# A change to a kernel

A Trainium2 kernel in raw Bass. Each change is traced through the code before it is run; then its result is given, and at the end why.

## The inputs

From the reference program:

~~~python
kernel_name = 'mk_decoder_postln_d1_seqx_r4_8b5b1a'
~~~

The reference program's inputs, by name, type and shape:

~~~text
x: float32 [16, 256, 256]
ctx_768: float32 [16, 256, 192]
L0_attn_mu_k: float32 [256]
L0_attn_mu_v: float32 [256]
L0_attn_mu_r: float32 [256]
L0_attn_Wk: float32 [256, 256]
L0_attn_Wv: float32 [256, 256]
L0_attn_Wr: float32 [256, 256]
L0_attn_W_out: float32 [256, 256]
L0_attn_w: float32 [256]
L0_attn_u: float32 [256]
L0_xattn_Wq: float32 [256, 256]
L0_xattn_bq: float32 [256]
L0_xattn_Wk: float32 [192, 256]
L0_xattn_bk: float32 [256]
L0_xattn_Wv: float32 [192, 256]
L0_xattn_bv: float32 [256]
L0_xattn_Wo: float32 [256, 256]
L0_xattn_bo: float32 [256]
L0_ffn_w_gate: float32 [16, 256]
L0_ffn_w1_e: float32 [16, 128, 256]
L0_ffn_w3_e: float32 [16, 128, 256]
L0_ffn_w2_e: float32 [16, 256, 128]
L0_ffn_w1_s: float32 [256, 256]
L0_ffn_w3_s: float32 [256, 256]
L0_ffn_w2_s: float32 [256, 256]
~~~

## The kernel

This version passes the check below. Parts that the changes do not touch are left out, as marked.

~~~python
from contextlib import ExitStack
import numpy as np
import concourse.bass as bass
from concourse import mybir
F32 = mybir.dt.float32
F32R = mybir.dt.float32r
ACT = mybir.ActivationFunctionType
ALU = mybir.AluOpType
AX = mybir.AxisListType
P = 128
L, TOK, D = 16, 256, 256
CKV = 192
CP = CKV // 2
NT = TOK // P
ND = D // P
HEADS, HD = 16, 16
HG = P // HD
E, F = 16, 128
GROUPS, TOPG, TOPK = 4, 2, 4
EG = E // GROUPS
BLK = E + 2
SCALE = float(HD) ** -0.5
CLAMP = 10000.0
EPS = 1e-5
HB = 2 * HD
QUAD = 4
RING = 6
PAIRS = L * HEADS // 2
class Event:
    def __init__(self, sem, per):
        self.sem, self.per = sem, per
    def at(self, l, k=None):
        return l * self.per + (self.per if k is None else k)
ROUTER_SIGNALS = [0, 6, 15, 17]
SELECTED = 14
PLANNED = 14
class Epoch:
    def __init__(self, k, first, steps, pair):
        self.k, self.first, self.steps, self.pair = k, first, steps, pair
        self.last = first + steps - 1
        self.blocks = NT * TOPK * steps + E
        self.pairs = self.blocks // 2
        self.cap = steps * TOK + P
        self.fill = steps * NT + 1
        self.dump = E * self.cap
EPOCHS = [Epoch(0, 0, 9, 0), Epoch(1, 9, 6, 44)]
DENSE = L - 1
ROUTED = sum(e.pairs for e in EPOCHS)
UNITS = ROUTED + E
EPOCH_OF = [e for e in EPOCHS for _ in range(e.steps)]
PAIR_EPOCH = [e for e in EPOCHS for _ in range(e.pairs)]
PLANS = {e.last + 2: e for e in EPOCHS}
# ... lines 53 to 60 stand in the diff
SPARE = DENSE * TOK * TOPK
LAST_T = {TAIL: 0, TAIL + 1: 1, TAIL + 2: 2, TAIL + 4: 3, TAIL + 5: 4, TAIL + 9: 5, TAIL + 10: 6, TAIL + 11: 8}
LAST_NORM = TAIL + 3
LAST_ROUTER = {TAIL + 6: 0, TAIL + 7: 1, TAIL + 8: 2}
LAST_COUNT, LAST_TURN, LAST_TABLES = TAIL + 1, TAIL + 5, TAIL + 6
LAST_PLAN = {TAIL + 2: 0, TAIL + 3: 1, TAIL + 4: 2}
FIRST = TAIL - START
LOADED = [START + EPOCHS[0].pairs + 6 + 7 * j // 4 for j in range(NT * EPOCHS[0].steps)]
LOADED += [START + ROUTED + 5 + j for j in range(NT * EPOCHS[1].steps)]
LOAD_AT = {u: j for j, u in enumerate(LOADED)}
COMBINED = [u + 2 for u in LOADED]
HALF_AT = {u: j for j, u in enumerate(COMBINED)}
WIDE = NT * EPOCHS[0].steps
WIDE_AT = {COMBINED[j] - 1: j for j in range(WIDE, NT * DENSE)}
RSQRT_AT = {COMBINED[NT * l + 1] + 2: l for l in range(DENSE)}
NORM_AT = {COMBINED[NT * (l + LATE)] + 1: l for l in range(DENSE - LATE)}
STORE_AT = {COMBINED[NT * (l + LATE)] + 2: l for l in range(DENSE - LATE)}
SUMMED = START + UNITS + 4
END = max(COMBINED[-1] + 2, SUMMED) + 1
VECS = ["mu_k", "mu_v", "mu_r", "w", "u", "bq", "bk"]
def decoder_layer(nc, x, xT, ctxT, vecs, rows, wproj, wctx, wo, w1, w3, w2, wg, ident, sel, sel2, picks, below, out):
    Xs = [nc.dram_tensor(f"Xs{e.k}", (e.dump + P, ROW), F32).ap() for e in EPOCHS]
    Yt = nc.dram_tensor("Yt", (SPARE, D), F32).ap()
    Base = nc.dram_tensor("Base", (L, P, NT, D), F32).ap()
    with ExitStack() as ctx:
        def sb(name, shape, dt=F32):
            return ctx.enter_context(nc.sbuf_tensor(name, shape, dt))
        def bank(name):
            return ctx.enter_context(nc.psum_tensor(name, [P, 512], F32))
        def sem(name):
            return ctx.enter_context(nc.semaphore(name))
        def event(name, per=1):
            return Event(sem(name), per)
        Wp = sb("Wp", [P, 5, ND, D])
        WK, WV, WR, WOUT, WQ = range(5)
        Wo = sb("Wo", [P, ND, D])
        Wc = sb("Wc", [CP, 2, 2, D])
        W13 = sb("W13", [P, ND, BLK, 2, F])
        W2 = sb("W2", [P, BLK, D])
        Wg = sb("Wg", [P, ND, E])
        idn = sb("idn", [P, P])
        selh = sb("selh", [HEADS, ND, P])
        lower = sb("lower", [P, E, E])
        ahead = sb("ahead", [P, P])
        heads_of = sb("heads_of", [P, P // HD])
        mask = sb("mask", [P, 2])
        ones = sb("ones", [P, P])
        numb = sb("numb", [P, 2 * E])
        index = sb("index", [P, 1])
        vec = sb("vec", [P, len(VECS), ND])
        bo_row = sb("bo_row", [P, D])
        decay = sb("decay", [P, ND])
# ... lines 113 to 121 left out
        cT = sb("cT", [CP, 2, 2, TOK])
# ... lines 123 to 187 left out
        four = ctx.enter_context(nc.psum_tensor("four", [P, 4, 512], F32))
# ... lines 189 to 192 left out
        def score_banks(n):
            return four[:, 2:4] if n < QUADS and n % 2 else bS
# ... lines 195 to 215 left out
        s_ctx = [sem("s_ctx0"), sem("s_ctx1")]
# ... lines 217 to 237 left out
        d_z1 = event("d_z1")
# ... lines 239 to 244 left out
        p_k = event("p_k")
# ... lines 246 to 292 left out
        p_xb = event("p_xb")
        a_xb = event("a_xb")
# ... lines 295 to 314 left out
        STEPS = range(-2, L)
        TAILS = range(TAIL, END)
        def gu_bank(i):
            return bT if i >= FIRST and i % 2 else bY
        def x_bank(i):
            return bM if i > FIRST and i % 2 else bC
        def late(i):
            return i + 1 >= FIRST
        def hid(i):
            return Sc[:, 0, 0, i % 2].rearrange("p (b f) -> p b f", b=2) if i >= FIRST else hidb[:, :, :]
# ... lines 325 to 328 left out
        def plan_bank(e):
            return bM if e.last + 3 < L else bO
        def slot_done(k):
            return p_slot.at(k - FIRST)
        @block.sync
        def _(sp):
# ... lines 335 to 343 left out
            def load_context(l):
                if l >= 2:
                    sp.wait_ge(p_v.sem, p_v.at(l - 2))
                sp.dma_start(cT[:, l % 2], ctxT[l].rearrange("(j p) t -> p j t", p=CP)).then_inc(s_ctx[l % 2], 16)
# ... lines 348 to 352 left out
            sp.dma_start(Wc[:, :, :, :], wctx.rearrange("w (j p) d -> p w j d", p=CP)).then_inc(s_att, 16)
# ... lines 354 to 411 left out
            def slot(s, g):
                a, b, t, u = s + 1, s + 2, s - 1, slot_of(s, g)
                i = u - START
# ... lines 415 to 418 left out
                if 0 <= a < L and 0 <= b < L and g == 4:
                    if s + 3 < L:
                        load_turned(s + 3)
                    load_context(b)
                if 0 <= a < L and 0 <= b < L and g == 5:
# ... lines 424 to 429 left out
                if 0 <= t < L and g == 7:
                    sp.wait_ge(d_acc.sem, d_acc.at(t))
                    sp.dma_start(Base[t], stg[:, :, :]).then_inc(s_base, 16)
            def tail(u):
                i = u - START
                if i == FIRST:
# ... lines 436 to 448 left out
            sp.dma_start(out[DENSE].rearrange("(t p) d -> p t d", p=P), stg[:, :, :]).then_inc(s_last, 16)
            for l in range(DENSE - LATE, DENSE):
                store(l)
            for p in range(OUTS):
                sp.wait_ge(s_out[p], 16 * ((DENSE + OUTS - 1 - p) // OUTS))
            sp.wait_ge(s_last, 16)
        @block.tensor
        def _(pe):
            mm = pe.matmul
            def proj(dst, w, src, n):
                for m in range(ND):
                    for j in range(n):
                        last = mm(dst[:, m, :], w[:, j, m * P:(m + 1) * P], src[:, j, :], start=(j == 0), stop=(j == n - 1))
                return last
            def token_proj(dst, w, src, n):
                for t in range(NT):
                    for j in range(n):
                        last = mm(dst[:, t, :], src[:, j, t * P:(t + 1) * P], w[:, j, :], start=(j == 0), stop=(j == n - 1))
                return last
            def turn(dst, src):
                for j in range(ND):
                    for t in range(NT):
                        last = pe.transpose(dst[:, j, t * P:(t + 1) * P], src[:, t, j * P:(j + 1) * P], idn[:, :])
                return last
            M, N = cols(bM), cols(bU)
            def first_part(s, n):
                if n == 0:
                    if s == 0:
                        pe.wait_ge(s_wk, 16)
                    else:
                        pe.wait_ge(a_q.sem, a_q.at(s - 1))
                    pe.wait_ge(g_mix.sem, g_mix.at(s, 1))
                    proj(M, Wp[:, WK], mix[:, 0], ND).then_inc(p_kvr.sem, 1)
                elif n == 1:
                    if s == 0:
                        pe.wait_ge(s_att, 32)
                    pe.wait_ge(g_mix.sem, g_mix.at(s, 2))
                    pe.wait_ge(a_ek.sem, a_ek.at(s))
                    proj(M, Wp[:, WV], mix[:, 1], ND).then_inc(p_kvr.sem, 1)
                elif n == 2:
                    pe.wait_ge(g_mix.sem, g_mix.at(s, 3))
                    pe.wait_ge(d_ekv.sem, d_ekv.at(s))
                    proj(M, Wp[:, WR], mix[:, 2], ND).then_inc(p_kvr.sem, 1)
            def context_v(s):
                if s >= 2:
                    pe.wait_ge(d_slots.sem, d_slots.at(s - 2))
                if s + 1 < L:
                    pe.wait_ge(a_thr.sem, a_thr.at(s + 1))
                if s in PLANS:
                    pe.wait_ge(d_plan.sem, d_plan.at(PLANS[s].k, 1))
                for t in range(NT):
                    for j in range(2):
                        last = mm(M[:, t, :], cT[:, s % 2, j, t * P:(t + 1) * P], Wc[:, 1, j, :], start=(j == 0), stop=(j == 1))
                last.then_inc(p_v.sem, 1)
            def project_out(s):
                if s:
# ... lines 505 to 517 stand in the diff
                pe.wait_ge(d_x1.sem, d_x1.at(s))
                pe.wait_ge(a_k.sem, a_k.at(s))
                if s - 1 in PLANS:
                    pe.wait_ge(d_rows.sem, d_rows.at(PLANS[s - 1].k))
                turn(M, x1).then_inc(p_x1T.sem, 1)
            def project_q(s):
                pe.wait_ge(a_x1T.sem, a_x1T.at(s))
                proj(M, Wp[:, WQ], x1T, ND).then_inc(p_q.sem, 1)
            def t_chunk(s, n):
                if n == 0:
                    if s:
                        pe.wait_ge(d_acc.sem, d_acc.at(s - 1))
                    pe.wait_ge(d_rr.sem, d_rr.at(s))
                    for t in range(NT):
                        last = pe.transpose(bU[0:HEADS, t * P:(t + 1) * P], rr[:, t], idn[:, :])
                    last.then_inc(p_rT.sem, 1)
                elif n == 1:
                    pe.wait_ge(a_rT.sem, a_rT.at(s))
                    pe.wait_ge(s_selh, 1)
                    for i in range(ND):
                        last = mm(N[:, i, :], selh[:, i, :], rT[:, :], start=True, stop=True)
                    last.then_inc(p_R.sem, 1)
                elif n == 2:
                    pe.wait_ge(d_ao.sem, d_ao.at(s))
                    if s == 0:
                        pe.wait_ge(s_wo, 16)
                    token_proj(N, Wo, ao, ND).then_inc(p_wo.sem, 1)
                elif n == 3:
                    pe.wait_ge(d_x2.sem, d_x2.at(s))
                    turn(N, x2[:, s % 2]).then_inc(p_x2T.sem, 1)
                elif n == 4:
                    pe.wait_ge(a_x2T.sem, a_x2T.at(s))
                    for t in range(NT):
                        for j in range(ND):
                            last = mm(bU[:, t * E:(t + 1) * E], x2T[:, j, t * P:(t + 1) * P], Wg[:, j, :], start=(j == 0), stop=(j == ND - 1))
                    last.then_inc(p_gate.sem, 1)
                elif n in (5, 6):
                    c = n - 5
                    if s == 0:
                        pe.wait_ge(s_ffn, 16 * 5)
                    if c:
                        pe.wait_ge(d_sh2.sem, d_sh2.at(s, 1))
                    else:
                        pe.wait_ge(a_gate.sem, a_gate.at(s))
                    for w in range(2):
                        for j in range(ND):
                            last = mm(N[:, w, :], W13[:, j, c, w, :], x2T[:, j, :], start=(j == 0), stop=(j == ND - 1))
                    last.then_inc(p_sg.sem, 1)
                elif n == 7:
                    if s == 0:
                        pe.wait_ge(s_small, 1)
                    if s + 3 < L:
                        pe.wait_ge(a_thr.sem, a_thr.at(s + 3))
                    elif s + 2 < L:
                        pe.wait_ge(a_q.sem, a_q.at(s + 2))
                    elif s + 1 < L:
# ... lines 574 to 578 left out
                    mm(bM[:, 0:E], ahead[:, :], picked[:, 0, :], start=True, stop=fresh)
                    if not fresh:
                        mm(bM[:, 0:E], ones[:, :], taken[:, s % 2, :], start=False, stop=True)
                    mm(bM[:, E:2 * E], ahead[:, :], picked[:, 1, :], start=True, stop=False)
                    last = mm(bM[:, E:2 * E], ones[:, :], picked[:, 0, :], start=False, stop=fresh)
                    if not fresh:
                        last = mm(bM[:, E:2 * E], ones[:, :], taken[:, s % 2, :], start=False, stop=True)
                    last.then_inc(p_pos.sem, 1)
                elif n == 8:
                    pe.wait_ge(d_sh2.sem, d_sh2.at(s, 2))
                    for t in range(NT):
                        for c in range(2):
                            last = mm(N[:, t, :], stg[:, c, t * P:(t + 1) * P], W2[:, c, :], start=(c == 0), stop=(c == 1))
                    last.then_inc(p_sy.sem, 1)
            def fold_bv():
# ... lines 594 to 600 left out
                for i in range(ND):
                    last = mm(N[:, 1, :], Sc[:, 1, 1, 0, i * P:(i + 1) * P], Wo[:, i, :], start=(i == 0), stop=(i == ND - 1))
                last.then_inc(p_bv.sem, 1)
            def count(e):
                pe.wait_ge(d_slots.sem, d_slots.at(e.last))
                if e.last + 3 < L:
                    pe.wait_ge(a_thr.sem, a_thr.at(e.last + 3))
                else:
                    pe.wait_ge(a_o.sem, a_o.at(L - 1))
                mm(plan_bank(e)[:, 0:E], ones[:, :], taken[:, (e.last + 1) % 2, :], start=True, stop=True).then_inc(p_cnt.sem, 1)
            def turn_plan(e):
                if e.last + 3 < L:
# ... lines 613 to 617 left out
            def score(n, m, t):
                s, g = divmod(n, HEADS // 2)
                r, j, odd = HB * (2 * (g % 2) + m), g // 4, g // 2 % 2
                return mm(cut(n)[:, m, t, :], QT[r:r + HB, s % 2, odd, j, t * P:(t + 1) * P], KT[r:r + HB, s % 2, j, :], start=True, stop=True)
            def scores(n):
                s, g = divmod(n, HEADS // 2)
                if n < QUADS and g % 2:
# ... lines 625 to 630 left out
                for t in range(NT):
                    for k in (n, n + 1) if n < QUADS else (n,):
                        for m in range(2):
                            last = score(k, m, t)
                last.then_inc(p_s.sem, 2 if n < QUADS else 1)
# ... lines 636 to 641 left out
            def values(q):
# ... lines 643 to 648 left out
                for k in range(NT):
                    for c in range(QUAD):
                        v = Vs[:, k, QUAD * i + c].rearrange("p b f -> p (b f)")[:, m * HD:m * HD + HB]
                        last = mm(cols(bO)[HB * c:HB * (c + 1), i, :], v, PT[:, (QUAD * q + c) % RING, k, :],
                                  start=(m == 0 and k == 0), stop=(m == 1 and k == NT - 1))
                last.then_inc(p_av.sem, 1)
            def turn_rows(i):
                pe.wait_ge(s_xb[i % XBUFS], 32 * (i // XBUFS + 1))
                if i == 0:
                    pe.wait_ge(d_clip.sem, d_clip.at(QUADS - 1))
                if i == FIRST + 1:
                    pe.wait_ge(a_v.sem, a_v.at(L - 1))
                    pe.wait_ge(d_slots.sem, d_slots.at(DENSE - 1))
                elif i > FIRST:
# ... lines 663 to 665 left out
                if 2 <= i <= FIRST:
# ... lines 667 to 671 left out
                if i <= FIRST:
                    last.then_inc(p_xb.sem, 1)
                return last
            def gate_up(i, w):
                if i < ROUTED:
                    pe.wait_ge(a_xb.sem, a_xb.at(i))
                if i == FIRST + 1:
                    pe.wait_ge(a_pt.sem, a_pt.at(2 * PAIRS - 1))
                elif i > FIRST:
# ... lines 681 to 683 left out
                for b in range(2):
                    for j in range(ND):
                        if i < ROUTED:
                            wj = W13[:, j].rearrange("p c n f -> p (c n f)")
                            last = mm(cols(gu_bank(i))[:, b, :], xbT[:, i % 2, j, b, :], wj[:, bass.ds(w[b], 2 * F)], start=(j == 0), stop=(j == ND - 1))
                        else:
                            wj = W13[:, j, 2 + i - ROUTED].rearrange("p n f -> p (n f)")
                            last = mm(cols(gu_bank(i))[:, b, :], x2T[:, j, b * P:(b + 1) * P], wj, start=(j == 0), stop=(j == ND - 1))
                if i < FIRST:
                    last.then_inc(p_gu.sem, 1)
                return last
            def turn_hidden(i):
                dst = bC
                pe.wait_ge(d_t2.sem, d_t2.at(i))
                if late(i):
                    dst = bS[:, 0]
                    if late(i - 1):
                        pe.wait_ge(a_h.sem, a_h.at(i - 1))
                    else:
                        pe.wait_ge(d_clip.sem, d_clip.at(PAIRS - 1))
                else:
                    if i:
                        pe.wait_ge(a_y.sem, a_y.at(i - 1))
                    if i + 1 < ROUTED:
                        pe.wait_ge(a_xb.sem, a_xb.at(i + 1))
                for b in range(2):
                    last = pe.transpose(dst[:, b * P:(b + 1) * P], hid(i)[:, b, :], idn[:, :])
                if not late(i):
                    last.then_inc(p_h.sem, 1)
                return last
            def down(i, w):
                pe.wait_ge(a_h.sem, a_h.at(i))
                w2f = W2[:, :, :].rearrange("p c d -> p (c d)")
                if i == ROUTED:
                    pe.wait_ge(d_cols.sem, d_cols.at(1))
                    pe.wait_ge(d_rows.sem, d_rows.at(1))
                    pe.wait_ge(d_acc.sem, d_acc.at(DENSE))
                if late(i - 1) and i < ROUTED:
                    pe.wait_ge(a_y.sem, a_y.at(i - 1))
                for b in range(2):
                    if i >= ROUTED:
                        last = mm((bO, bU)[b][:, 0:D], turned(i)[:, b, :], W2[:, 2 + i - ROUTED, :], start=(i == ROUTED), stop=(i == UNITS - 1))
                    elif late(i):
                        last = mm(bS[:, 1, b * D:(b + 1) * D], turned(i)[:, b, :], w2f[:, bass.ds(w[b], D)], start=True, stop=True)
                    else:
                        last = mm(cols(bC)[:, b, :], turned(i)[:, b, :], w2f[:, bass.ds(w[b], D)], start=True, stop=True)
                if not late(i):
                    last.then_inc(p_y.sem, 1)
                return last
            weights = {}
            def load_weights(i, b):
                if i < ROUTED:
                    if b == 0:
                        pe.wait_ge(d_rows.sem, d_rows.at(PAIR_EPOCH[i].k))
                    weights.setdefault(i, []).append(pe.value_load(w_of[0:1, 2 * i + b:2 * i + b + 1], min_val=2 * 2 * F, max_val=(BLK - 1) * 2 * F))
            def slot(s, g):
                n, a, b, t = 8 * s + g, s + 1, s + 2, s - 1
                i = slot_of(s, g) - START
# ... lines 742 to 747 stand in the diff
                    count(PLANS[s])
                if s == -1 and g == 0:
                    fold_bv()
                if T and g == 1:
                    t_chunk(t, 1)
# ... lines 753 to 763 stand in the diff
                    first_part(b, 2)
                if 0 <= i - 1 < ROUTED:
                    turn_hidden(i - 1)
                if 0 <= i < ROUTED:
                    if i == 0:
                        load_weights(0, 0)
                        load_weights(0, 1)
                    gate_up(i, weights[i])
                    load_weights(i + 1, 0)
                if 0 <= i - 1 < ROUTED:
                    down(i - 1, weights.pop(i - 1))
                if 0 <= i < ROUTED:
                    load_weights(i + 1, 1)
                if g % 2 == 0 and 0 <= n - 2 < PAIRS:
                    values(n // 2 - 1)
                if T and g == 0:
                    t_chunk(t, 0)
                if heads:
                    turn_probs(n, 1)
                if 0 <= s < L and g == 0:
                    context_v(s)
                if A and g == 1:
                    project_out(a)
                if T and g == 3:
                    t_chunk(t, 3)
                if s in PLANS and g == 3:
# ... lines 790 to 797 stand in the diff
                    t_chunk(t, 6)
                if T and g == 7:
                    t_chunk(t, 7)
                    t_chunk(t, 8)
                if 0 <= i + 1 < ROUTED:
                    turn_rows(i + 1)
            def tail(u):
                i = u - START
                if i == FIRST:
                    turn_rows(i + 1)
                if i < UNITS:
                    last = gate_up(i, weights.get(i))
                load_weights(i + 1, 0)
                if i + 2 < ROUTED:
                    last = turn_rows(i + 2)
                if late(i - 2) and i - 2 < UNITS:
                    last = turn_hidden(i - 2)
                if late(i - 4):
                    last = down(i - 4, weights.pop(i - 4, None))
                last.then_inc(p_slot.sem, 1)
                load_weights(i + 1, 1)
                if u == TAIL:
                    values(PAIRS // 2 - 1)
                if u in LAST_T:
                    t_chunk(DENSE, LAST_T[u])
                if u == LAST_COUNT:
                    count(EPOCHS[1])
                if u == LAST_TURN:
                    turn_plan(EPOCHS[1])
            pe.wait_ge(s_zero, 1)
            for s in STEPS:
                for g in range(8):
                    slot(s, g)
            for u in range(TAIL, SUMMED):
                tail(u)
        @block.scalar
        def _(act):
            fn = act.activation
            M = bM[:, :]
            def flat(t):
                return t.rearrange("p a b -> p (a b)")
            act.wait_ge(s_vec, 16)
            fn(ew[:, :], vec[:, 3, :], ACT.Exp).then_inc(s_ew, 1)
            fn(eu[:, :], vec[:, 4, :], ACT.Exp)
            act.wait_ge(s_ew, 1)
            fn(decay[:, :], ew[:, :], ACT.Exp, scale=-1.0).then_inc(s_decay, 1)
            act.wait_ge(s_qb, 1)
            def exp_k(s):
                act.wait_ge(p_kvr.sem, p_kvr.at(s, 1))
                if s:
                    act.wait_ge(g_state.sem, g_state.at(s - 1))
                fn(flat(ek), M, ACT.Exp).then_inc(a_ek.sem, 1)
            def tanh_r(s):
# ... lines 851 to 853 left out
                fn(flat(thr), M, ACT.Tanh, scale=0.5).then_inc(a_thr.sem, 1)
            def copy_k(s):
                act.wait_ge(p_k.sem, p_k.at(s))
# ... lines 857 to 861 left out
            def copy_v(s):
# ... lines 863 to 865 left out
                for t in range(NT):
                    v = M[:, t * D:(t + 1) * D].rearrange("p (i c m f) -> p i c m f", i=ND, m=2, c=QUAD)
# ... lines 868 to 871 left out
            def copy_x1(s):
                act.wait_ge(p_x1T.sem, p_x1T.at(s))
                fn(flat(x1T), M, ACT.Copy).then_inc(a_x1T.sem, 1)
# ... lines 875 to 900 left out
            def t_chunk(s, n):
                if n == 0:
                    act.wait_ge(p_rT.sem, p_rT.at(s))
                    fn(rT[:, :], bU[0:HEADS, 0:TOK], ACT.Copy).then_inc(a_rT.sem, 1)
                elif n == 3:
                    act.wait_ge(p_x2T.sem, p_x2T.at(s))
                    fn(flat(x2T[:, :, :]), bU[:, :], ACT.Copy).then_inc(a_x2T.sem, 1)
                elif n == 4:
                    act.wait_ge(p_gate.sem, p_gate.at(s))
                    fn(gth[:, :], bU[:, 0:NT * E], ACT.Tanh, scale=0.5).then_inc(a_gate.sem, 1)
                elif n in (5, 6):
                    c = n - 5
                    act.wait_ge(p_sg.sem, p_sg.at(s, c + 1))
                    if s:
                        act.wait_ge(s_base, 16 * s)
                    fn(stg[:, c, :], bU[:, 0:TOK], ACT.Tanh, scale=0.5).then_inc(a_stg.sem, 1)
            def copy_rows(i):
                if i > FIRST:
                    act.wait_ge(p_slot.sem, slot_done(max(i - 2, FIRST)))
# ... lines 920 to 923 left out
                if i == FIRST + 1:
# ... lines 925 to 928 left out
            def tanh_gate(i):
                if i >= FIRST:
# ... lines 931 to 946 left out
            def copy_y(i):
                if late(i):
                    act.wait_ge(p_slot.sem, slot_done(i + 4))
                    if not late(i - 1):
                        act.wait_ge(p_av.sem, p_av.at(4 * L - 1))
# ... lines 952 to 967 left out
            def slot(s, g):
                n, a, b, t = 8 * s + g, s + 1, s + 2, s - 1
                i = slot_of(s, g) - START
                heads, A, B, T = 0 <= n < PAIRS, 0 <= a < L, 0 <= b < L, 0 <= t < L
# ... lines 972 to 975 left out
                if A and g == 3:
                    copy_k(a)
                if A and g == 4:
                    copy_x1(a)
                if A and g == 5:
# ... lines 981 to 995 left out
                if T and g == 0:
                    copy_out(t)
                    t_chunk(t, 0)
                if 0 <= s < L and g == 0:
                    copy_v(s)
                if T and g == 3:
                    t_chunk(t, 3)
                if T and g == 4:
                    t_chunk(t, 4)
                if T and g == 5:
                    t_chunk(t, 5)
                if B and g == 5:
                    exp_k(b)
                if T and g == 6:
                    t_chunk(t, 6)
            def tail(u):
                i = u - START
                if i == FIRST:
                    copy_rows(i)
                else:
                    if i == FIRST + 1:
# ... lines 1017 to 1025 left out
                if u == TAIL:
                    copy_out(DENSE)
                if u in LAST_T:
                    t_chunk(DENSE, LAST_T[u])
# ... lines 1030 to 1036 left out
            for l in range(DENSE - LATE, DENSE):
                norm_out(l)
        @block.vector
        def _(dve):
            stt, tt, ts = dve.scalar_tensor_tensor, dve.tensor_tensor, dve.tensor_scalar
            M = cols(bM)
# ... lines 1043 to 1093 left out
            def weigh_k(s):
# ... lines 1095 to 1098 left out
                tt(ekv, ek, M, ALU.mult).then_inc(d_ekv.sem, 1)
# ... lines 1100 to 1103 left out
            def finish_wkv(s):
                dve.wait_ge(a_thr.sem, a_thr.at(s))
                dve.wait_ge(g_den.sem, g_den.at(s))
                stt(flat(num), flat(thr), 1.0, flat(num), ALU.add, ALU.mult).then_inc(d_num.sem, 1)
                dve.wait_ge(d_rden.sem, d_rden.at(s))
                dve.wait_ge(d_num.sem, d_num.at(s))
                tt(num, num, den, ALU.mult).then_inc(d_wkv.sem, 1)
            def add_x(s):
                dve.wait_ge(p_wout.sem, p_wout.at(s))
                dve.wait_ge(s_x, 16 * (s + 1))
                stt(x1[:, :, :], M, 0.5, x1[:, :, :], ALU.mult, ALU.add).then_inc(d_z1.sem, 1)
                dve.wait_ge(d_z1.sem, d_z1.at(s))
# ... lines 1116 to 1125 left out
            def t_chunk(s, n):
                if n == 0:
                    dve.wait_ge(a_exp.sem, a_exp.at(HEADS * (s + 1) - 1))
                    dve.reciprocal(rr[:, :, :], rs[:, s % 2]).then_inc(d_rr.sem, 1)
                elif n == 1:
                    dve.wait_ge(p_R.sem, p_R.at(s))
                    dve.wait_ge(a_o.sem, a_o.at(s))
                    tt(ao[:, :, :], ao[:, :, :], cols(bU), ALU.mult).then_inc(d_ao.sem, 1)
                elif n == 2:
                    dve.wait_ge(p_wo.sem, p_wo.at(s))
                    dve.wait_ge(g_x1b.sem, g_x1b.at(s))
                    if s >= 2:
                        dve.wait_ge(s_sent[s % 2], 16 * NT * TOPK * (s // 2))
                        dve.wait_ge(d_acc.sem, d_acc.at(s - 2))
                    tt(x2[:, s % 2, :, 0:D], x1b[:, s % 2], cols(bU), ALU.add).then_inc(d_z2.sem, 1)
            def router(s, part):
# ... lines 1142 to 1186 left out
                elif s == DENSE:
# ... lines 1188 to 1220 left out
            def hidden(i):
# ... lines 1222 to 1225 left out
                if i == FIRST:
                    dve.wait_ge(p_t.sem, p_t.at(2 * PAIRS - 1))
                elif i > FIRST:
# ... lines 1229 to 1240 left out
            def sum_dense():
                dve.wait_ge(p_slot.sem, slot_done(UNITS + 3))
                dve.wait_ge(d_acc.sem, d_acc.at(DENSE))
# ... lines 1244 to 1278 left out
                    after()
                    tt(bend[:, :], bfirst[:, 0:E], bnum[:, :], ALU.add)
                    did(ts(bshift[:, :], bfirst[:, :], -float(P), None, ALU.mult))
                    after()
                    did(stt(bshift[:, :], numb[:, 0:E + 1], float(e.cap), bshift[:, :], ALU.mult, ALU.add))
                    did(ts(bhot[:, 0:E], bend[:, :], index[:, 0:1], None, ALU.is_le))
                else:
                    after()
                    did(dve.tensor_reduce(bof[:, :], bhot[:, 0:E], AX.X, ALU.add))
                    after()
                    ts(bcol[:, 1:2], bof[:, :], float(E - 1), float(2 * F), ALU.min, ALU.mult)
                    did(ts(bhot[:, :], numb[:, 0:E + 1], bof[:, 0:1], None, ALU.is_equal))
                    after()
                    did(tt(bhot[:, :], bhot[:, :], bshift[:, :], ALU.mult))
                    after()
                    did(dve.tensor_reduce(bcol[:, 0:1], bhot[:, :], AX.X, ALU.add))
                    after()
                    did(stt(bcol[:, 0:1], index[:, :], float(P), bcol[:, 0:1], ALU.mult, ALU.add))
                    after()
                    did(ts(bcol[:, 1:2], bcol[:, 1:2], float(2 * 2 * F), None, ALU.add))
                    ts(bcol[:, 0:1], bcol[:, 0:1], float(e.dump), None, ALU.min).then_inc(d_cols.sem, 1)
                assert step[0] == PLAN_PARTS[part + 1]
            def tables(e):
                dve.wait_ge(p_cols.sem, p_cols.at(e.k))
                r = 2 * e.pair
                dve.tensor_copy(fetch_of[0:1, r:r + e.blocks], plan_bank(e)[0:1, 0:e.blocks])
                dve.tensor_copy(w_of[0:1, r:r + e.blocks], plan_bank(e)[0:1, P:P + e.blocks]).then_inc(d_rows.sem, 1)
            def combine(j):
                l, t = divmod(j, NT)
                total = acc[:, l % OUTS]
                if t == 0 and l >= OUTS:
                    dve.wait_ge(s_out[l % OUTS], 16 * (l // OUTS))
                y = yg[:, j % AHEAD]
                dve.wait_ge(s_yg[j % AHEAD], 32 * (j // AHEAD + 1))
                if j < WIDE:
                    tt(y[:, 0:2, :], y[:, 0:2, :], y[:, 2:4, :], ALU.add).then_inc(d_wide.sem, 1)
                    dve.wait_ge(d_wide.sem, d_wide.at(j))
                else:
                    dve.wait_ge(g_wide.sem, g_wide.at(j - WIDE))
                tt(y[:, 0, :], y[:, 0, :], y[:, 1, :], ALU.add).then_inc(d_two.sem, 1)
                dve.wait_ge(d_two.sem, d_two.at(j))
                tt(total[:, t, :], y[:, 0, :], y[:, TOPK, :], ALU.add).then_inc(d_sum.sem, 1)
                if t:
                    dve.wait_ge(d_sum.sem, d_sum.at(j))
                    moments(2 + l % 4, l // 4, total)
                elif l >= LATE:
                    finish(l - LATE)
            def finish(l):
                n = 2 + l % 4
                dve.wait_ge(g_rstd[n].sem, g_rstd[n].at(l // 4))
                stt(shift[:, l % 4, :], mv[:, n, :, 0], -1.0, rstd[:, n, :], ALU.mult, ALU.mult).then_inc(d_shift.sem, 1)
            def slot(s, g):
# ... lines 1331 to 1338 stand in the diff
                    norm(1, t, x2[:, t % 2, :, 0:D], x2[:, t % 2, :, 0:D], d_x2)
                if 0 <= n + 2 < PAIRS:
# ... lines 1341 to 1348 stand in the diff
                if T and g == 1:
                    t_chunk(t, 1)
                if T and g == 2:
                    t_chunk(t, 2)
                    dve.wait_ge(d_z2.sem, d_z2.at(t))
                    moments(1, t, x2[:, t % 2, :, 0:D])
                if A and g == 2:
                    norm(0, a, x1, x1, d_x1)
                if s in PLANS and g == 3:
                    tables(PLANS[s])
                if T and g == 6:
                    shared_hidden(t, 0)
                if T and g == 7:
                    shared_hidden(t, 1)
                if 0 <= i < ROUTED:
                    hidden(i)
                if T and g == 5:
                    router(t, 0)
                if T and g == 6:
                    router(t, 1)
                if B and g == 6:
                    weigh_k(b)
# ... lines 1371 to 1382 stand in the diff
                    t_chunk(DENSE, LAST_T[u])
                if u == LAST_NORM - 1:
                    dve.wait_ge(d_z2.sem, d_z2.at(DENSE))
                    moments(1, DENSE, x2[:, DENSE % 2, :, 0:D])
                if u == LAST_NORM:
                    norm(1, DENSE, x2[:, DENSE % 2, :, 0:D], x2[:, DENSE % 2, :, 0:D], d_x2)
                if u in LAST_PLAN:
                    plan(EPOCHS[1], LAST_PLAN[u])
                if u == LAST_TABLES:
                    tables(EPOCHS[1])
                if u in LAST_ROUTER:
                    router(DENSE, LAST_ROUTER[u])
                if u in LAST_T and LAST_T[u] in (5, 6):
                    shared_hidden(DENSE, LAST_T[u] - 5)
                if u in LAST_T and LAST_T[u] == 8:
                    shared_sum(DENSE)
                if u == SUMMED:
                    sum_dense()
                if u in HALF_AT:
                    combine(HALF_AT[u])
            for s in STEPS:
                for g in range(8):
                    slot(s, g)
            for u in TAILS:
                tail(u)
            norm(6, 0, stg, stg, d_last)
            for l in range(DENSE - LATE, DENSE):
                finish(l)
        @block.gpsimd
        def _(pool):
            def rsqrt(n, s):
                pool.wait_ge(d_vpe[n].sem, d_vpe[n].at(s))
                pool.tensor_tensor(rstd[:, n, :], vpe[:, n, :], mhalf[:, :], ALU.pow).then_inc(g_rstd[n].sem, 1)
            def final_rsqrt(l):
                rsqrt(2 + l % 4, l // 4)
            def mixes(s):
                pool.wait_ge(s_xT[s % 2], 16 * (s // 2 + 1))
                now, before = xTs[:, s % 2], xTs[:, 1 - s % 2]
                if s:
                    pool.wait_ge(p_kvr.sem, p_kvr.at(s - 1))
                pool.tensor_tensor(dx, now, before, ALU.subtract).then_inc(g_dx.sem, 1)
                pool.wait_ge(g_dx.sem, g_dx.at(s))
                for m in range(3):
                    mu = vec[:, m, :].rearrange("p (j a) -> p j a", a=1).to_broadcast([P, ND, TOK])
                    if m == 2:
                        pool.wait_ge(g_dmix.sem, g_dmix.at(s, 2))
                    pool.tensor_tensor(mix[:, m], dx, mu, ALU.mult).then_inc(g_dmix.sem, 1)
                    pool.wait_ge(g_dmix.sem, g_dmix.at(s, m + 1))
                    pool.tensor_tensor(mix[:, m], mix[:, m], before, ALU.add).then_inc(g_mix.sem, 1)
            def sums(s):
                pool.wait_ge(a_ek.sem, a_ek.at(s))
                pool.wait_ge(d_ekv.sem, d_ekv.at(s))
# ... lines 1435 to 1449 left out
            def send(s, part):
                if not 0 <= s < DENSE:
# ... lines 1452 to 1465 left out
                pool.wait_ge(g_dest.sem, g_dest.at(s, part + 1))
                for t in range(NT):
                    q = t * TOPK + part
                    pool.indirect_dma_start(Xs[EPOCH_OF[s].k], bass.IndirectOffsetOnAxis(ap=slots[:, s % 2, q:q + 1], axis=0),
                                            x2[:, s % 2, t, :], None).then_inc(s_sent[s % 2], 16)
            def add_bo(s):
                if s == 0:
                    pool.wait_ge(d_bo.sem, 2)
                pool.wait_ge(d_x1.sem, d_x1.at(s))
                if s >= 2:
                    pool.wait_ge(d_z2.sem, d_z2.at(s - 2))
                for n in range(NT):
                    last = pool.tensor_tensor(x1b[:, s % 2, n, :], x1[:, n, :], bo_row[:, :], ALU.add)
                last.then_inc(g_x1b.sem, 1)
            def scatter(i):
                pool.wait_ge(a_y.sem, a_y.at(i))
                for b in range(2):
                    pool.indirect_dma_start(Yt, bass.IndirectOffsetOnAxis(ap=dests[:, i % IDS, b:b + 1], axis=0),
                                            y_rows(i)[:, b, :], None, bounds_check=SPARE - 1, oob_is_err=False).then_inc(s_yb[i % 4], 16)
            def step(s):
                a, b, t = s + 1, s + 2, s - 1
                A, B, T = 0 <= a < L, 0 <= b < L, 0 <= t < L
                def pairs(g):
                    if slot_of(s, g) - START - 2 >= 0:
                        scatter(slot_of(s, g) - START - 2)
                pairs(0)
                send(s - 2, 0)
                if B:
                    mixes(b)
                pairs(1)
                pairs(2)
                if A:
                    rsqrt(0, a)
                if T:
                    rsqrt(1, t)
                send(s - 2, 1)
                pairs(3)
                if A:
                    add_bo(a)
                pairs(4)
                if A and a + 1 < L:
                    state(a)
                send(s - 2, 2)
                pairs(5)
                send(s - 2, 3)
                pairs(6)
                if B:
                    sums(b)
                pairs(7)
            def wide(j):
                y = yg[:, j % AHEAD]
                pool.wait_ge(s_yg[j % AHEAD], 32 * (j // AHEAD + 1))
# ... lines 1518 to 1524 stand in the diff
                if u in WIDE_AT:
                    wide(WIDE_AT[u])
                if u in RSQRT_AT:
                    final_rsqrt(RSQRT_AT[u])
                if u == LAST_NORM - 1:
                    rsqrt(1, DENSE)
                if 0 <= u - TAIL < TOPK:
                    send(DENSE - 1, u - TAIL)
            pool.iota(numb[:, :], [[1, 2 * E]], base=0, channel_multiplier=0, allow_small_or_imprecise_dtypes=True).then_inc(s_numb, 1)
            pool.iota(ahead[:, :], [[1, P]], base=0, channel_multiplier=-1, allow_small_or_imprecise_dtypes=True).then_inc(s_numb, 1)
            pool.iota(index[:, :], [[1, 1]], base=0, channel_multiplier=1, allow_small_or_imprecise_dtypes=True).then_inc(s_numb, 1)
            pool.wait_ge(s_zero, 1)
            pool.iota(blank[:, D:D + 1], [[1, 1]], base=SPARE, channel_multiplier=0, allow_small_or_imprecise_dtypes=True).then_inc(s_blank, 1)
            pool.wait_ge(s_vec, 16)
            pool.wait_ge(s_decay, 1)
            for s in STEPS:
                step(s)
            for u in TAILS:
                tail(u)
            rsqrt(6, 0)
def kernel(**inputs):
    import concourse.bacc as _bacc
    from concourse.bass_utils import run_bass_kernel_spmd as _run
    a = {k: np.asarray(v) for k, v in inputs.items()}
    at, xa, ff = "L0_attn_", "L0_xattn_", "L0_ffn_"
    def column(v):
        return v.reshape(ND, P).T
    p = np.arange(P)
    same = (p[:, None] // HD % 2 == p[None, :] // 64) & (p[:, None] % HD == p[None, :] % HD)
    block = p[None, :] // HD % 4
    picks = np.stack([same & (block % 2 == 0), same & (block % 2 == 1), same & (block < 2), same & (block >= 2)]).astype(np.float32)
    arrays = {
        "x": a["x"],
        "xT": a["x"].transpose(0, 2, 1),
        "ctxT": a["ctx_768"].transpose(0, 2, 1),
        "vecs": np.stack([column(a[at + "mu_k"]), column(a[at + "mu_v"]), column(a[at + "mu_r"]), column(a[at + "w"]),
                          column(a[at + "u"]), column(a[xa + "bq"]), column(a[xa + "bk"])], axis=1),
        "rows": np.stack([np.broadcast_to(a[xa + "bv"], (P, D)), np.broadcast_to(a[xa + "bo"], (P, D))]),
        "wproj": np.stack([a[at + "Wk"].T, a[at + "Wv"].T, a[at + "Wr"].T, a[at + "W_out"].T, a[xa + "Wq"]]),
        "wctx": np.stack([a[xa + "Wk"], a[xa + "Wv"]]),
        "wo": a[xa + "Wo"],
        "w1": np.concatenate([a[ff + "w1_s"], a[ff + "w1_e"].reshape(E * F, D)]).T,
        "w3": np.concatenate([a[ff + "w3_s"], a[ff + "w3_e"].reshape(E * F, D)]).T,
        "w2": np.concatenate([a[ff + "w2_s"].T.reshape(2, P, D), a[ff + "w2_e"].transpose(0, 2, 1)]),
        "wg": a[ff + "w_gate"].T,
        "ident": np.eye(P, dtype=np.float32),
        "sel": (np.arange(2 * HEADS)[:, None, None] % HEADS == HG * np.arange(ND)[None, :, None] + p[None, None, :] // HD).astype(np.float32),
        "sel2": np.concatenate([np.concatenate([np.eye(E), np.zeros((E, 1))], 1), np.concatenate([np.eye(E), np.ones((E, 1))], 1)]).astype(np.float32),
        "picks": picks,
        "below": np.ascontiguousarray(np.broadcast_to(np.tril(np.ones((E, E), np.float32), -1), (P, E, E))),
    }
    nc = _bacc.Bacc("TRN2", target_bir_lowering=False, num_devices=1)
# ... lines 1577 to 1580 left out
    out = nc.dram_tensor("out", (L, TOK, D), F32, kind="ExternalOutput").ap()
    decoder_layer(nc, *args, out)
    return _run(nc, [arrays], core_ids=[0]).results[0]["out"]
~~~

## The check

Each version is built for the chip and then run in the instruction-level simulator with its race detector on. The run must end, and the outputs must be finite and agree with the reference within bounds. A version can fail by a data race, a semaphore race, a deadlock, NaN or inf, wrong values, a read of memory that it has not written, or a refusal by the build. The simulator fills memory that was never written with NaN and refuses most reads of bytes that still belong to an earlier tile.

## Change 1, to the kernel above

~~~diff
--- before.py
+++ after.py
@@ -53,8 +53,8 @@
 PLAN_PARTS = [0, 3, 8, PLANNED]
 def slot_of(s, g):
     return 8 * (s + 2) + g
-START = slot_of(11, 6)
-QUADS = START - slot_of(0, 0)
+START = slot_of(15, 7)
+QUADS = (START - slot_of(0, 0)) // 2 * 2
 TAIL = slot_of(L, 0)
 AHEAD, LATE, OUTS, XBUFS, IDS = 3, 2, 4, 3, 12
 ROW = D + 16
@@ -505,13 +505,14 @@
                     pe.wait_ge(a_v.sem, a_v.at(s - 1))
                 pe.wait_ge(d_wkv.sem, d_wkv.at(s))
                 token_proj(M, Wp[:, WOUT], num, ND).then_inc(p_wout.sem, 1)
-            def context_k(s):
-                pe.wait_ge(s_ctx[s % 2], 16 * (s // 2 + 1))
-                pe.wait_ge(d_z1.sem, d_z1.at(s))
-                for m in range(ND):
-                    for j in range(2):
-                        last = mm(M[:, m, :], Wc[:, 0, j, m * P:(m + 1) * P], cT[:, s % 2, j, :], start=(j == 0), stop=(j == 1))
-                last.then_inc(p_k.sem, 1)
+            def context_k(s, m):
+                if m == 0:
+                    pe.wait_ge(s_ctx[s % 2], 16 * (s // 2 + 1))
+                    pe.wait_ge(d_z1.sem, d_z1.at(s))
+                for j in range(2):
+                    last = mm(M[:, m, :], Wc[:, 0, j, m * P:(m + 1) * P], cT[:, s % 2, j, :], start=(j == 0), stop=(j == 1))
+                if m == ND - 1:
+                    last.then_inc(p_k.sem, 1)
             def turn_x1(s):
                 if s == 0:
                     pe.wait_ge(s_const, 16 * 4)
@@ -742,6 +743,10 @@
                 heads, A, B, T = 0 <= n < PAIRS, 0 <= a < L, 0 <= b < L, 0 <= t < L
                 if 0 <= n + 2 < PAIRS:
                     scores(n + 2)
+                if A and g == 3:
+                    context_k(a, 0)
+                if A and g == 5:
+                    project_q(a)
                 if heads:
                     turn_probs(n, 0)
                 if s in PLANS and g == 0:
@@ -753,11 +758,11 @@
                 if T and g == 2:
                     t_chunk(t, 2)
                 if A and g == 3:
-                    context_k(a)
+                    context_k(a, 1)
                 if A and g == 4:
                     turn_x1(a)
-                if A and g == 5:
-                    project_q(a)
+                if T and g == 5:
+                    t_chunk(t, 5)
                 if B and g == 6:
                     first_part(b, 1)
                 if B and g == 7:
@@ -790,8 +795,6 @@
                     turn_plan(PLANS[s])
                 if T and g == 4:
                     t_chunk(t, 4)
-                if T and g == 5:
-                    t_chunk(t, 5)
                 if B and g == 5:
                     first_part(b, 0)
                 if T and g == 6:
@@ -1331,8 +1334,8 @@
                 n, a, b, t, u = 8 * s + g, s + 1, s + 2, s - 1, slot_of(s, g)
                 i = u - START
                 A, B, T = 0 <= a < L, 0 <= b < L, 0 <= t < L
-                if T and g == 0:
-                    t_chunk(t, 0)
+                if A and g == 0:
+                    finish_wkv(a)
                 if A and g == 2:
                     add_x(a)
                 if T and g == 3:
@@ -1341,8 +1344,6 @@
                     clip(n + 2)
                 if s == -1 and g == 0:
                     fold_bv()
-                if A and g == 0:
-                    finish_wkv(a)
                 if s in PLANS and g == 0:
                     for part in range(3):
                         plan(PLANS[s], part)
@@ -1371,12 +1372,12 @@
                 if T and g == 7:
                     router(t, 2)
                     shared_sum(t)
+                if 0 <= s < L and g == 7:
+                    t_chunk(s, 0)
                 if B and g == 7:
                     invert(b)
             def tail(u):
                 i = u - START
-                if u == TAIL:
-                    t_chunk(DENSE, 0)
                 if FIRST < i <= UNITS:
                     hidden(i - 1)
                 if u in LAST_T and LAST_T[u] in (1, 2):
@@ -1518,7 +1519,7 @@
                 pool.tensor_tensor(y[:, 0:2, :], y[:, 0:2, :], y[:, 2:4, :], ALU.add).then_inc(g_wide.sem, 1)
             def tail(u):
                 i = u - START
-                if i == FIRST:
+                if i == FIRST and i >= 2:
                     scatter(i - 2)
                 if late(i - 5) and i - 5 < ROUTED:
                     scatter(i - 5)
~~~

### Trace

1. Hunks in order.
 - Constants: START moves from slot_of(11,6)=110 to slot_of(15,7)=143. QUADS goes from 94 to (143-16)//2*2=126. TAIL stays 144, so FIRST=TAIL-START goes from 34 to 1. LOADED, COMBINED, SUMMED and END shift by 33.
 - PE `context_k`: split by m, writing the bM halves; waits at m==0, p_k increment at m==1.
 - PE slot: `context_k(a, 0)` and `project_q(a)` go before `turn_probs(n, 0)`; `t_chunk(t, 5)` goes before the gate_up work.
 - DVE slot: `finish_wkv(a)` moves to the top. `t_chunk(·,0)` (rr, d_rr) moves from slot (s+1,0) and TAIL to (s,7).
 - Pool tail: `scatter(i - 2)` at i == FIRST gains the guard i>=2.

2. Scores. Quad mode takes even n together with n+1, so QUADS must be even; 126 is even, and pairs 126 and 127 go singly. `score_banks` gives four[:, 2:4] only to odd n<126. `turn_rows(0)` runs in slot 142 (i+1=0) and waits d_clip.at(125), count 126. DVE's `clip(n + 2)` reaches 125 at n=123, slot 139. The wait is satisfiable.

3. Split context_k. m=0 waits s_ctx and d_z1.at(a), and add_x(a) is issued on DVE at g=2. m=0 and m=1 are separate closed groups in disjoint columns of bM. The second start clears bits, not data, by the Trainium skill's PSUM page, and m=0 has no further matmul. The increment sits on the last matmul, and TensorE matmuls complete in program order, so p_k covers both halves.

4. project_q moved up. It waits a_x1T.at(a), which ACT issues at g=4 after reading bM; x1T is then complete. Nothing between its old and new places on PE at g=5 writes bM, apart from `first_part(b, 0)`, which remains later. `t_chunk(t, 5)` waits a_gate.at(t), ACT's g=4 read of bU. Both close.

5. Does the early reciprocal overwrite rr or miss exps? It waits a_exp.at(16(s+1)-1), the last head of step s, whose probabilities PE turns in that same slot. rr of step s-1 was read by PE's transposes before p_R.at(s-1), which DVE waited for at (s,1). Step 15 is produced at (15,7), ahead of PE's `t_chunk(DENSE, 0)` at TAIL. finish_wkv keeps its own waits on a_thr and g_den, whose producers are issued in earlier steps. No cycle is visible there.

6. Unit counts with FIRST=1. In slots only i=0 runs: gate_up(0), hidden(0), and turn_rows(0) and turn_rows(1). In the tail, i=2 gives turn_hidden(0) because late(0) is 1>=1, i=4 gives down(0), and i=5 gives scatter(0). Old scatter(FIRST-2) would be scatter(-1); the new guard drops it. Each unit from 0 is turned, gated, put down and scattered once. ROUTED=44+32=76 and UNITS=92. SUMMED=143+96=239 and COMBINED[-1]=143+76+5+11+2=237, so END=240. Indexing holds.

7. FIRST was even (34) and is odd now (1). Which tail lines depend on parity? `x_bank` returns `bM if i > FIRST and i % 2 else bC`.
 - Old: units to 34 used bC, 35 used bM, 36 used bC.
 - New: unit 0 bC, unit 1 bC (1 > 1 is false), unit 2 bC (even), unit 3 bM.
 So two consecutive units, 1 and 2, share bC.

8. Is there a wait between them? PE slot 143 ends with `turn_rows(i + 1)`, i.e. turn_rows(1) into bC, incrementing p_xb. ACT's `if i == FIRST: copy_rows(i)` reads bC for unit 1 in the tail at u=144 and produces a_xb.at(1). On PE, tail u=144 begins with `if i == FIRST: turn_rows(i + 1)`, i.e. turn_rows(2), before gate_up(1), whose `pe.wait_ge(a_xb.sem, a_xb.at(i))` would have been the protection. In the old trace the first call wrote bM, and unit 36 reached bC only after gate_up(34) had waited for a_xb.at(34).

9. Waits in turn_rows(2): `s_xb[2]` for 32; then the `i == FIRST + 1` branch, which waits a_v.at(15) and d_slots.at(14). The `elif i > FIRST` waits are not taken, and `2 <= i <= FIRST` is false for i=2. a_v.at(15) comes from ACT's copy_v in slot (15,0), long before copy_rows(1). d_slots.at(14) comes from DVE's router, not from ACT's copy. s_xb[2] is the first load of buffer 2 among three, so it needs no copy of unit 1. That branch was built for bM, as its a_v wait shows. Part of lines 667 to 671 is left out, but the printed conditions leave no evident wait there for a_xb.at(1).

10. Consequence: PE transposes of unit 2 write bC while ACT may still be waiting to read, or be reading, unit 1's rows from bC. This is one bank and all quadrants, a TensorE write against a ScalarE read. The PSUM page says such an overlap raises PSUM_COLLISION and is not arbitrated. If PE is far ahead, unit 1's rows are replaced.

11. Second parity place: `gu_bank(1)` is bT, because i>=FIRST and odd, while the wait on a_pt.at(2*PAIRS-1) stands only at i == FIRST+1 = 2. Old unit 35 was both the first bT user and the one waiting. gate_up(1) does wait a_xb.at(1), an ACT increment issued in the tail. If the last probability copies are issued earlier on ACT's FIFO queue, that covers them. Those calls are left out, so this place stays weaker than step 8.

12. turn_hidden(0) uses bS[:, 0] after d_clip.at(PAIRS-1). turn_rows(3) writes bM after the a_v wait already passed on PE. These hold. ACT's and sync's tail bodies are left out.

13. Weighing: the moved blocks on PE, DVE and Pool close. The odd FIRST makes turn_rows(2) write bC with no wait for ACT's copy_rows(1), which nothing printed orders. The race stands whatever the timing and is met at the first tail slot, before any wrong output can be compared. No cycle was found ahead of it. The forecast is a data race on PSUM bank bC.

Verdict before the run: it fails with a data race (chance of passing: 9 in 100).

### Result

The version failed with a data race.

~~~text
PsumBankConflict: PSUM bank conflict (core 0): Activation READ(four) and the earlier PE WRITE(four) both use PSUM bank 2, partitions 0-31, and nothing orders them: the earlier instruction is PE instruction #3066 and engine Activation is only synchronized with PE instructions through #3062.
Prior Instruction I-7104 :  PE Matmult out=[dt.float32@four_set+1408:[[2048, 128], [1, 128]]] in=[dt.float32@idn_set:[[128, 128], [1, 128]], dt.float32@xb_set+1488:[[1632, 128], [1, 128]]] start_tensor_calc=True stop_tensor_calc=True is_transpose=True tile_size=(128, 128) tile_position=(0, 0) 
Current Instruction I-14074 : ACT Activation wait:S[p_xb]>=2 out=[dt.float32@xbT_set+512:[[1024, 128], [1, 512]]] in=[dt.float32@four_set+1024:[[2048, 128], [1, 512]], 0, 1, 0] func=ActivationFunctionType.Copy  update:S[a_xb]++1
~~~

## Trying a fix

Steps 7 to 10 found it. I-7104 reads `xb_set+1488`, buffer 2, hence `turn_rows(2)`; I-14074, waiting `p_xb`>=2, is `copy_rows(1)`. ACT knows PE through #3062, not #3066. FIRST must be even; moving START also restores every parity choice, including step 11's `gu_bank`.

~~~diff
--- before.py
+++ after.py
@@ -54,5 +54,5 @@
 def slot_of(s, g):
     return 8 * (s + 2) + g
-START = slot_of(15, 7)
+START = slot_of(15, 6)
 QUADS = (START - slot_of(0, 0)) // 2 * 2
 TAIL = slot_of(L, 0)
~~~

START becomes 142, FIRST 2, QUADS stays 126. Units 2, 3 and 4 use bC, bM and bC, and `gate_up(2)` waits for `a_xb.at(2)` before `turn_rows(4)`. START is exactly four steps after its old place, so slot phases match the passing kernel. `scatter(0)` runs at TAIL; COMBINED ends at 236, SUMMED is 238, END 239. Left-out tail waits with small unit numbers remain the risk, but they likely follow the old pattern, so passing is favoured. Chance of passing: 77 in 100.

The patched version passed the check.

The run confirms the cure: with FIRST = 2 the patched version passes, though it was not run on a chip. "FIRST must be even" is too strong: choosing banks by `(i - FIRST) % 2` could also separate the pair, and a wait for `a_xb.at(1)` before `turn_rows(2)` could order it; neither was run. The patch gives up one slot of the START move. The rounding in QUADS and the guard `i >= 2` now change nothing, so no run tests their need. `x_bank` still breaks for another odd FIRST.

## Why change 1 failed

The rule, from the code and the Trainium skill's PSUM page, is that a TensorE write must be ordered after another engine's earlier read of the same bank and quadrant. Before the change FIRST = 34 supplied that order: the early call turned unit 35 into bM, and unit 36 reached bC only after `gate_up(34)` had waited for `a_xb.at(34)`.

On a chip (not run) the overlap would do harm too: on one bank and quadrant it raises PSUM_COLLISION and spoils reads, and a late copy would take unit 2's rows.

The trace in hindsight. The forecast was right: a data race on bC. Steps 7 and 8 decided it, and they hold. Step 9 rested partly on the left-out lines 667 to 671: unit 2 does not take the branch `if 2 <= i <= FIRST`, but the transposes that set `last` must stand in those lines too; the result settles that no wait orders the pair. Step 6 is too wide in its "each unit from 0": units 76 to 91 read `x2T` in `gate_up`, and are neither turned by `turn_rows` nor scattered. Step 11's doubt, `gu_bank(1)` being bT while the `a_pt` wait stands at unit 2, is not settled by the message. The patched version does not have it: FIRST = 2 makes unit 3 both the first bT user and the unit that waits.

To carry over. When a change moves a phase boundary that bank choice tests together with `i % 2`, check its parity, and list the bank and the previous reader's wait for the last unit before the boundary and the first units after it.
